# A change to a kernel

A Trainium2 kernel in raw Bass. Each change is traced through the code before it is run; then its result is given, and at the end why.

## The inputs

From the reference program:

~~~python
kernel_name = 'mk_vit_tower_cls_d1_tok_img1024_r4_31c033'
~~~

The reference program's inputs, by name, type and shape:

~~~text
x: float32 [64, 3, 96, 96]
cls_tok: float32 [1, 1, 256]
L0_tok_W: float32 [256, 768]
L0_tok_b: float32 [256]
L0_tok_pos_embd: float32 [1, 36, 256]
L0_attn_Wq: float32 [256, 256]
L0_attn_Wk: float32 [256, 256]
L0_attn_Wv: float32 [256, 256]
L0_attn_Wo: float32 [256, 256]
L0_ffn_gate_w: float32 [16, 256]
L0_ffn_gate_bias: float32 [16]
L0_ffn_w1: float32 [16, 128, 256]
L0_ffn_w2: float32 [16, 256, 128]
L0_ffn_w3: float32 [16, 128, 256]
L0_ffn_ws1: float32 [128, 256]
L0_ffn_ws2: float32 [256, 128]
L0_ffn_ws3: float32 [128, 256]
~~~

## The kernel

This version passes the check below.

~~~python
from contextlib import ExitStack
import numpy as np
import concourse.bass as bass
from concourse import mybir
ALU = mybir.AluOpType
ACT = mybir.ActivationFunctionType
AX = mybir.AxisListType
F32 = mybir.dt.float32
F32R = mybir.dt.float32r
BF16 = mybir.dt.bfloat16
P = 128
B, N, D = 64, 37, 256
HEADS, HD = 16, 16
PC = 6
E, TOPK = 16, 4
GROUPS, TOPG = 4, 2
ITERS = 8
IMGS = B // ITERS
TOK = IMGS * N
TILES = -(-TOK // P)
ROWS = [min(P, TOK - P * t) for t in range(TILES)]
PAIRS = IMGS // 2
HG = 8
NE = E + 1
EPS = 1e-5
NEG = -1e30
SPAN = 64 + N
FILL = {"next": 1, "norm1": 1, "v": 1, "att0a": 1, "att0b": 1, "att1a": 1, "att1b": 1, "att2a": 1, "att2b": 1,
        "att3a": 1, "att3b": 1, "att4a": 1, "att4b": 1, "wo": 1, "norm2": 1, "turn2": 1,
        "route0": 1, "route1": 1, "route2": 1}
assert sum(FILL.values()) == NE + 2
SPLIT = {"turn1": (0, 1, 2), "v": (3,), "att0a": (4,), "att0b": (5,), "att1a": (6,), "att1b": (7, 8), "att2a": (9,),
         "att2b": (10, 11), "att3a": (12,), "att3b": (13, 14), "att4a": (15,), "att4b": (16,)}
assert sum(SPLIT.values(), ()) == tuple(range(NE))
def build(nc, xT, wpT, pos, bias, wqkvo, gateT, gbias, wexp, ident, causal, hmask, vmask, below, out, comb_dram):
    with ExitStack() as ctx:
        def sb(name, shape, dt=F32):
            return ctx.enter_context(nc.sbuf_tensor(name, shape, dt))
        wp_s = sb("wp_s", [P, PC, D])
        tab = sb("tab", [P, TILES, D])
        w_s = sb("w_s", [P, 4, 2, D])
        gate_s = sb("gate_s", [P, 2, E])
        gb_s = sb("gb_s", [P, TILES, E])
        wexp_h = sb("wexp_h", [P, NE, 6, P], F32R)
        wexp_l = sb("wexp_l", [P, NE, 6, P], F32R)
        id_s = sb("id_s", [P, P])
        idb_s = sb("idb_s", [P, SPAN], BF16)
        causal_s = sb("causal_s", [P, HG, N], BF16)
        hmask_s = sb("hmask_s", [P, HG])
        vmask_s = sb("vmask_s", [2 * N, 2])
        below_s = sb("below_s", [P, E, E])
        half_s = sb("half_s", [P, 1])
        eps_s = sb("eps_s", [P, 1])
        shared_s = sb("shared_s", [P, 1])
        x_s = sb("x_s", [P, PC, TOK])
        h_nat = sb("h_nat", [P, TILES, D])
        xn = sb("xn", [P, TILES, D])
        h2 = sb("h2", [P, TILES, D])
        hnT = h2[:].rearrange("p t d -> p (t d)")[:, 0:2 * TOK].rearrange("p (c t) -> p c t", c=2)
        turn = sb("turn", [P, 4 * TOK])
        tT = turn[:, 0:2 * TOK].rearrange("p (c t) -> p c t", c=2)
        v_sb = turn[0:2 * N, 0:PAIRS * D].rearrange("p (m d) -> p m d", d=D)
        st = sb("st", [P, 2, TILES, 6])
        mv = sb("mv", [P, 2, TILES, 2])
        ve = sb("ve", [P, 2, TILES])
        rstd = sb("rstd", [P, 2, TILES])
        qT = sb("qT", [P, 2, IMGS, N])
        kT = sb("kT", [P, 2, IMGS, N])
        oT = qT[:].rearrange("p g m t -> p g (m t)")
        work = sb("work", [P, 4 * HG * N + 2 * HEADS * N])
        bdk = work[:, 0:4 * HG * N].rearrange("p (g m n) -> p g m n", g=2, m=2)
        ex = work[:, 4 * HG * N:].rearrange("p (b h k) -> p b h k", b=2, h=HEADS)
        ecmp = work[:, 0:2 * TILES * E * E].rearrange("p (s t e f) -> p s t e f", s=2, t=TILES, e=E)
        causal_f = work[:, 0:HG * N].rearrange("p (h k) -> p h k", h=HG)
        tmp = sb("tmp", [P, 12 * P])
        th, s1, us, gs = (tmp[:, TOK * n:TOK * n + TOK] for n in range(4))
        bdv = sb("bdv", [2 * N, IMGS, D])
        nmax = sb("nmax", [P, 2, HEADS])
        rsum = sb("rsum", [P, 2, HEADS])
        rinv = sb("rinv", [P, 2, HEADS])
        ptT = sb("ptT", [2 * N, 8, 2, N])
        lg = sb("lg", [P, TILES, E])
        lg1 = sb("lg1", [P, TILES, E])
        sc = sb("sc", [P, TILES, E])
        biased = sb("biased", [P, TILES, E])
        gmax = sb("gmax", [P, TILES, GROUPS])
        gcmp = sb("gcmp", [P, 2, TILES, GROUPS, GROUPS])
        grank = sb("grank", [P, TILES, GROUPS])
        keep = sb("keep", [P, TILES, GROUPS])
        kneg = sb("kneg", [P, TILES, GROUPS])
        sm = sb("sm", [P, TILES, E])
        rank = sb("rank", [P, TILES, E])
        comb = sb("comb", [P, TILES, E])
        combT = sb("combT", [E, TOK])
        x_h = sb("x_h", [P, 2, 2, TOK], F32R)
        x_l = sb("x_l", [P, 2, 2, TOK], F32R)
        h2T = sb("h2T", [P, 2, 2, TOK])
        cb = sb("cb", [P, 2, 2, TOK])
        raw = [a.rearrange("p (c q) -> p c q", c=6) for a in
               (tmp[:, 0:6 * P], tmp[:, 6 * P:12 * P], cb[:].rearrange("p b e t -> p (b e t)")[:, 0:6 * P],
                h2T[:].rearrange("p b c t -> p (b c t)")[:, 0:6 * P])]
        SLOTS = len(raw)
        g_h = sb("g_h", [P, 2, TOK], F32R)
        g_l = sb("g_l", [P, 2, TOK], F32R)
        yo = sb("yo", [P, 2, TOK])
        front = [ctx.enter_context(nc.psum_tensor(f"front{b}", [P, 512], F32)) for b in range(4)]
        ps_h1, ps_h3, ps_y0, ps_y1 = (ctx.enter_context(nc.psum_tensor(n, [P, 512], F32))
                                      for n in ("ps_h1", "ps_h3", "ps_y0", "ps_y1"))
        names = """x_in w_in raw_in0 raw_in1 raw_in2 raw_in3 raw_h raw_l0 raw_l1 tab_sum init
        banks_zero wp_in table_in v_ok v_in patched h_ok h_stat h_agg h_var h_rstd xn_ok xT_ps hnT_ok qk_ps qk_ok v_ps bdv_ok
        bdk0 bdk1 s_ps s_max s_sub s_exp s_sum s_inv s_norm pt_ps pt_ok o_ps o_ok
        wo_ps h2_ok h2_stat h2_agg h2_var h2_rstd x2_ok t2_ps t2_ok xh_ok xl_ok lg_ps lg_exp
        route_step comb_ok ct_ps ct_ok cb_stored cb_in0 cb_in1
        h1_ps h3_ps th_ok s1_ok u_ok y_out g_ok gh_ok gl_ok y_ps yo_ok stored""".split()
        S = {n: ctx.enter_context(nc.semaphore(n)) for n in names}
        block = ctx.enter_context(nc.Block())
        TABLE_LOADS = 3
        CONST_LOADS = 7
        INITS = 6
        ROUTE_STEPS = 18
        PATCH_BANKS = (2, 3, 0)
        def tile(t):
            return slice(P * t, P * t + ROWS[t])
        def parity(buf, i):
            return buf[:, bass.ds(i % 2, 1)].rearrange("p b c t -> p (b c) t")
        def passes(slot):
            before = 0
            for name, n in FILL.items():
                if name == slot:
                    return range(before - 1, before - 1 + n)
                before += n
            return range(0)
        @block.sync
        def _(sp):
            sp.dma_start(wp_s[:], wpT).then_inc(S["wp_in"], 16)
            for dst, src in ((tab[:], pos), (h2[:], bias), (id_s[:], ident)):
                sp.dma_start(dst, src).then_inc(S["table_in"], 16)
            for dst, src in ((w_s[:], wqkvo), (causal_f, causal), (hmask_s[:], hmask), (vmask_s[:], vmask), (gate_s[:], gateT),
                             (gb_s[:], gbias), (below_s[:], below)):
                sp.dma_start(dst, src).then_inc(S["w_in"], 16)
            def load_experts(es):
                for e in es:
                    if e >= SLOTS:
                        sp.wait_ge(S[f"raw_l{e % 2}"], (e - SLOTS) // 2 + 1)
                    sp.dma_start(raw[e % SLOTS], wexp[:, e]).then_inc(S[f"raw_in{e % SLOTS}"], 16)
            def values(i):
                sp.wait_ge(S["v_ok"], (i + 1) * PAIRS)
                for r in range(2):
                    for im in range(2):
                        sp.dma_start(bdv[N * r:N * r + N].rearrange("t (p m) d -> t p m d", m=2)[:, :, im],
                                     v_sb[N * im:N * im + N]).then_inc(S["v_in"], 16)
            def next_images(i):
                sp.wait_ge(S["patched"], (i + 1) * TILES)
                sp.dma_start(x_s[:], xT[bass.ds(i + 1, 1)].rearrange("i p c t -> p (i c) t")) \
                    .then_inc(S["x_in"], 16)
            def weights_rows(i, first):
                sp.wait_ge(S["ct_ok"], i + 1)
                sp.dma_start(comb_dram[bass.ds(i, 1)].rearrange("i e t -> (i e) t"), combT[:]) \
                    .then_inc(S["cb_stored"], 16)
                if not first:
                    sp.wait_ge(S["yo_ok"], i)
                    sp.dma_start(out[:, :, bass.ds((i - 1) * TOK, TOK)], yo[:]).then_inc(S["stored"], 16)
                sp.wait_ge(S["cb_stored"], (i + 1) * 16)
            def spread(i, q, first):
                if q >= 2:
                    sp.wait_ge(S["g_ok"], i * NE + 2 * q - 1)
                elif not first:
                    sp.wait_ge(S["g_ok"], (i - 1) * NE + NE - 2 + 2 * q)
                src = comb_dram[bass.ds(i, 1), 2 * q:2 * q + 2].rearrange("i e t -> i (e t)")
                sp.dma_start(cb[:, q % 2].rearrange("p e t -> p (e t)"), src.to_broadcast([P, 2 * TOK])) \
                    .then_inc(S[f"cb_in{q % 2}"], 16)
            def iteration(i, first, more):
                weights_rows(i, first)
                for q in range(2):
                    spread(i, q, first)
                values(i + 1)
                if more:
                    next_images(i + 1)
                for q in range(2, E // 2):
                    spread(i, q, first)
            sp.sem_inc(S["stored"], 16)
            load_experts(range(SLOTS + 2))
            values(0)
            load_experts(range(SLOTS + 2, NE))
            next_images(0)
            for odd in range(2):
                sp.wait_ge(S[f"raw_l{odd}"], (NE + 1 - odd) // 2)
            iteration(0, True, True)
            with sp.Fori(1, ITERS - 2) as i:
                iteration(i, False, True)
            iteration(ITERS - 2, False, False)
            weights_rows(ITERS - 1, False)
            for q in range(E // 2):
                spread(ITERS - 1, q, False)
            for slot in range(2):
                sp.wait_ge(S[f"cb_in{slot}"], 16 * ITERS * E // 4)
            sp.wait_ge(S["yo_ok"], ITERS)
            sp.dma_start(out[:, :, (ITERS - 1) * TOK:ITERS * TOK], yo[:]).then_inc(S["stored"], 16)
            sp.wait_ge(S["stored"], 16 * (ITERS + 1))
        @block.gpsimd
        def _(pool):
            pool.memset(half_s[:], -0.5).then_inc(S["init"], 1)
            pool.memset(eps_s[:], EPS).then_inc(S["init"], 1)
            pool.memset(shared_s[:], 0.5).then_inc(S["init"], 1)
            pool.wait_ge(S["init"], INITS)
            pool.wait_ge(S["w_in"], 16 * CONST_LOADS)
            def weigh(j, k):
                pool.wait_ge(S["u_ok"], j * NE + k + 1)
                if k >= 1:
                    q = (k - 1) // 2
                    pool.wait_ge(S[f"cb_in{q % 2}"], 16 * (j * (E // 4) + q // 2 + 1))
                if k >= 1:
                    pool.wait_ge(S["gl_ok"], j * NE + k)
                weights = cb[:, (k - 1) // 2 % 2, (k - 1) % 2] if k else shared_s[:].to_broadcast([P, TOK])
                pool.tensor_tensor(gs, us, weights, ALU.mult).then_inc(S["g_ok"], 1)
            def experts(j, slot):
                if j is None:
                    for e in SPLIT.get(slot, ()):
                        if e % 2 == 0:
                            pool.wait_ge(S["raw_h"], e + 1)
                            pool.tensor_tensor(wexp_l[:, e], raw[e % SLOTS], wexp_h[:, e].bitcast(F32),
                                               ALU.subtract).then_inc(S["raw_l0"], 1)
                else:
                    for k in passes(slot):
                        if k + 1 < NE:
                            weigh(j, k + 1)
                    if slot == "route2":
                        pool.wait_ge(S["y_out"], j + 1)
                        pool.tensor_tensor(yo[:], yo[:], parity(h2T, j), ALU.add).then_inc(S["yo_ok"], 1)
            def rstds(i, which, tiles, agg, var, done):
                for t in tiles:
                    r = ROWS[t]
                    pool.wait_ge(S[agg], i * TILES + t + 1)
                    pool.tensor_tensor(ve[0:r, which, t:t + 1], mv[0:r, which, t, 1:2], eps_s[0:r],
                                       ALU.add).then_inc(S[var], 1)
                    pool.wait_ge(S[var], i * TILES + t + 1)
                    pool.tensor_tensor(rstd[0:r, which, t:t + 1], ve[0:r, which, t:t + 1], half_s[0:r],
                                       ALU.pow).then_inc(S[done], 1)
            def iteration(i, j, more):
                for slot in ("norm1", "turn1"):
                    experts(j, slot)
                def heads_apart(p):
                    if p == 0:
                        pool.wait_ge(S["qk_ok"], i * 4 + 4)
                    else:
                        pool.wait_ge(S["s_ps"], i * PAIRS + p)
                    pool.tensor_tensor(
                        bdk[:, 1].rearrange("p m (h k) -> p m h k", h=HG),
                        kT[:, 1, 2 * p:2 * p + 2, None, :].to_broadcast([P, 2, HG, N]),
                        hmask_s[:, None, :, None].to_broadcast([P, 2, HG, N]),
                        ALU.mult).then_inc(S["bdk1"], 1)
                heads_apart(0)
                experts(j, "v")
                for p in range(PAIRS + 1):
                    if p + 1 < PAIRS:
                        heads_apart(p + 1)
                    experts(j, f"att{p}a")
                    if p < PAIRS:
                        pool.wait_ge(S["s_inv"], i * PAIRS + p + 1)
                        pool.tensor_tensor(ex[0:SPAN, p % 2], ex[0:SPAN, p % 2],
                                           rinv[0:SPAN, p % 2, :, None].to_broadcast([SPAN, HEADS, N]),
                                           ALU.mult).then_inc(S["s_norm"], 1)
                    experts(j, f"att{p}b")
                experts(j, "wo")
                rstds(i, 1, range(TILES), "h2_agg", "h2_var", "h2_rstd")
                for slot in ("norm2", "turn2", "route0", "route1"):
                    experts(j, slot)
                if more:
                    rstds(i + 1, 0, range(2), "h_agg", "h_var", "h_rstd")
                experts(j, "route2")
                experts(i, "next")
                if more:
                    rstds(i + 1, 0, range(2, TILES), "h_agg", "h_var", "h_rstd")
            rstds(0, 0, range(TILES), "h_agg", "h_var", "h_rstd")
            iteration(0, None, True)
            with pool.Fori(1, ITERS - 1) as i:
                iteration(i, i - 1, True)
            iteration(ITERS - 1, ITERS - 2, False)
            for slot in list(FILL)[1:]:
                experts(ITERS - 1, slot)
        @block.scalar
        def _(act):
            act.dma_start(x_s[:], xT[0]).then_inc(S["x_in"], 16)
            def experts(j, slot):
                if j is None:
                    for e in SPLIT.get(slot, ()):
                        act.wait_ge(S[f"raw_in{e % SLOTS}"], 16 * (e // SLOTS + 1))
                        act.activation(wexp_h[:, e], raw[e % SLOTS], ACT.Copy).then_inc(S["raw_h"], 1)
                else:
                    for k in passes(slot):
                        if k + 1 < NE:
                            act.wait_ge(S["h1_ps"], j * NE + k + 2)
                            if k >= 0:
                                act.wait_ge(S["s1_ok"], j * NE + k + 1)
                            act.activation(th, ps_h1[:, 0:TOK], ACT.Tanh, scale=0.5).then_inc(S["th_ok"], 1)
                        if 0 <= k < NE:
                            act.wait_ge(S["g_ok"], j * NE + k + 1)
                            if k >= 2:
                                act.wait_ge(S["y_ps"], j * NE + k - 1)
                            act.activation(g_h[:, k % 2], gs, ACT.Copy).then_inc(S["gh_ok"], 1)
                    if slot == "route2":
                        act.wait_ge(S["y_ps"], (j + 1) * NE)
                        act.wait_ge(S["stored"], 16 * (j + 1))
                        act.activation(yo[:, 0], ps_y0[:, 0:TOK], ACT.Copy)
                        act.activation(yo[:, 1], ps_y1[:, 0:TOK], ACT.Copy).then_inc(S["y_out"], 1)
            def iteration(i, j):
                experts(j, "norm1")
                for t in range(TILES):
                    act.wait_ge(S["xT_ps"], i * TILES + t + 1)
                    act.activation(hnT[:, :, tile(t)],
                                   front[2 + t % 2][:, 0:2 * P].rearrange("p (c t) -> p c t", c=2)[:, :, 0:ROWS[t]],
                                   ACT.Copy).then_inc(S["hnT_ok"], 1)
                experts(j, "turn1")
                for n in range(4):
                    g, is_k = divmod(n, 2)
                    act.wait_ge(S["qk_ps"], i * 4 + n + 1)
                    act.activation((kT if is_k else qT)[:, g], front[n][:, 0:TOK].rearrange("p (m t) -> p m t", t=N),
                                   ACT.Copy, scale=1.0 if is_k else HD ** -0.5).then_inc(S["qk_ok"], 1)
                for p in range(PAIRS):
                    act.wait_ge(S["v_ps"], i * PAIRS + p + 1)
                    act.activation(v_sb[:, p], front[p][0:2 * N, 0:D], ACT.Copy).then_inc(S["v_ok"], 1)
                experts(j, "v")
                for p in range(PAIRS + 1):
                    experts(j, f"att{p}a")
                    if p < PAIRS:
                        act.wait_ge(S["s_sub"], i * PAIRS + p + 1)
                        act.activation(ex[0:SPAN, p % 2], ex[0:SPAN, p % 2], ACT.Exp).then_inc(S["s_exp"], 1)
                    if p >= 1:
                        q = p - 1
                        for hf in range(2):
                            act.wait_ge(S["pt_ps"], (i * PAIRS + q) * 2 + hf + 1)
                            act.activation(
                                ptT[:, 4 * hf:4 * hf + 4],
                                front[2 + hf][0:2 * N, :].rearrange("p (c m t) -> p c m t", c=4, m=2)[:, :, :, 0:N],
                                ACT.Copy).then_inc(S["pt_ok"], 1)
                    if p < PAIRS:
                        act.wait_ge(S["v_in"], (i + 1) * 64)
                        for odd in range(2):
                            vals = bdv[:, 2 * p:2 * p + 2].rearrange("t m (g o d) -> t (m g) o d", o=2, d=HD)[:, :, odd]
                            act.activation(vals, vals, ACT.Copy, scale=vmask_s[:, odd:odd + 1]).then_inc(S["bdv_ok"], 1)
                    experts(j, f"att{p}b")
                experts(j, "wo")
                experts(j, "norm2")
                if j is None:
                    act.wait_ge(S["raw_l1"], NE // 2)
                for t in range(TILES):
                    act.wait_ge(S["t2_ps"], i * TILES + t + 1)
                    turned = front[2 + t % 2][:].rearrange("p (c t) -> p c t", c=4)[:, :, 0:ROWS[t]]
                    act.activation(tT[:, :, tile(t)], turned[:, 2:4], ACT.Copy).then_inc(S["t2_ok"], 1)
                    act.activation(parity(h2T, i)[:, :, tile(t)], turned[:, 0:2], ACT.Copy).then_inc(S["t2_ok"], 1)
                act.wait_ge(S["w_in"], 16 * CONST_LOADS)
                act.wait_ge(S["t2_ok"], (i + 1) * TILES * 2)
                act.activation(parity(x_h, i), tT, ACT.Copy).then_inc(S["xh_ok"], 1)
                experts(j, "turn2")
                act.wait_ge(S["lg_ps"], i + 1)
                act.activation(lg[:], front[0][:, 0:TILES * E].rearrange("p (t e) -> p t e", e=E), ACT.Exp,
                               scale=-1.0).then_inc(S["lg_exp"], 1)
                for slot in ("route0", "route1", "route2"):
                    experts(j, slot)
                experts(i, "next")
                act.wait_ge(S["ct_ps"], i + 1)
                act.activation(combT[:], front[1][0:E, 0:TOK], ACT.Copy).then_inc(S["ct_ok"], 1)
            iteration(0, None)
            with act.Fori(1, ITERS) as i:
                iteration(i, i - 1)
            for slot in list(FILL)[1:]:
                experts(ITERS - 1, slot)
        @block.vector
        def _(dve):
            for b in front:
                dve.memset(b[:], 0.0).then_inc(S["banks_zero"], 1)
            dve.memset(xn[:], 0.0).then_inc(S["init"], 1)
            dve.wait_ge(S["table_in"], 16 * TABLE_LOADS)
            dve.tensor_tensor(tab[:], tab[:], h2[:], ALU.add).then_inc(S["tab_sum"], 1)
            dve.wait_ge(S["w_in"], 16 * CONST_LOADS)
            dve.tensor_copy(idb_s[:], id_s[:, 0:SPAN]).then_inc(S["init"], 1)
            dve.tensor_copy(causal_s[:], causal_f).then_inc(S["init"], 1)
            dve.wait_ge(S["tab_sum"], 1)
            def experts(j, slot):
                if j is None:
                    for e in SPLIT.get(slot, ()):
                        if e % 2 == 1:
                            dve.wait_ge(S["raw_h"], e + 1)
                            dve.tensor_tensor(wexp_l[:, e], raw[e % SLOTS], wexp_h[:, e].bitcast(F32),
                                              ALU.subtract).then_inc(S["raw_l1"], 1)
                    return
                for k in passes(slot):
                    if k + 1 < NE:
                        dve.wait_ge(S["th_ok"], j * NE + k + 2)
                        if k >= 0:
                            dve.wait_ge(S["u_ok"], j * NE + k + 1)
                        dve.scalar_tensor_tensor(s1, th, 1.0, ps_h1[:, 0:TOK], ALU.add,
                                                 ALU.mult).then_inc(S["s1_ok"], 1)
                    if 0 <= k < NE:
                        dve.wait_ge(S["gh_ok"], j * NE + k + 1)
                        if k >= 2:
                            dve.wait_ge(S["y_ps"], j * NE + k - 1)
                        dve.tensor_tensor(g_l[:, k % 2], gs, g_h[:, k % 2].bitcast(F32),
                                          ALU.subtract).then_inc(S["gl_ok"], 1)
                    if k + 1 < NE:
                        dve.wait_ge(S["s1_ok"], j * NE + k + 2)
                        dve.wait_ge(S["h3_ps"], j * NE + k + 2)
                        if k >= 0:
                            dve.wait_ge(S["g_ok"], j * NE + k + 1)
                        dve.tensor_tensor(us, s1, ps_h3[:, 0:TOK],
                                          ALU.mult).then_inc(S["u_ok"], 1)
            def norm_stats(i, t, which, bank, ps, other, res, pre):
                r = ROWS[t]
                dve.wait_ge(S[ps], i * TILES + t + 1)
                dve.tensor_tensor(res[0:r, t], front[bank][0:r, 0:D], other[0:r, t],
                                  ALU.add).then_inc(S[pre + "_ok"], 1)
                dve.wait_ge(S[pre + "_ok"], i * TILES + t + 1)
                dve.bn_stats(st[0:r, which, t], res[0:r, t]).then_inc(S[pre + "_stat"], 1)
                dve.wait_ge(S["w_in"], 16 * CONST_LOADS)
                dve.wait_ge(S[pre + "_stat"], i * TILES + t + 1)
                dve.bn_aggr(mv[0:r, which, t], st[0:r, which, t]).then_inc(S[pre + "_agg"], 1)
            def norm_apply(i, which, res, pre, done):
                for t in range(TILES):
                    r = ROWS[t]
                    dve.wait_ge(S[pre + "_agg"], i * TILES + t + 1)
                    dve.wait_ge(S[pre + "_rstd"], i * TILES + t + 1)
                    dve.tensor_scalar(xn[0:r, t], res[0:r, t], mv[0:r, which, t, 0:1],
                                      rstd[0:r, which, t:t + 1], ALU.subtract, ALU.mult).then_inc(S[done], 1)
            def embed_stats(i, t):
                norm_stats(i, t, 0, PATCH_BANKS[t], "patched", tab, h_nat, "h")
            def embed_apply(i):
                norm_apply(i, 0, h_nat, "h", "xn_ok")
            def iteration(i, j, more):
                experts(j, "norm1")
                experts(j, "turn1")
                def heads_apart(p):
                    if p == 0:
                        dve.wait_ge(S["qk_ok"], i * 4 + 4)
                    if p >= 1:
                        dve.wait_ge(S["s_ps"], i * PAIRS + p)
                    dve.tensor_tensor(
                        bdk[:, 0].rearrange("p m (h k) -> p m h k", h=HG),
                        kT[:, 0, 2 * p:2 * p + 2, None, :].to_broadcast([P, 2, HG, N]),
                        hmask_s[:, None, :, None].to_broadcast([P, 2, HG, N]),
                        ALU.mult).then_inc(S["bdk0"], 1)
                heads_apart(0)
                experts(j, "v")
                for p in range(PAIRS + 1):
                    if p < PAIRS:
                        dve.wait_ge(S["s_ps"], i * PAIRS + p + 1)
                        for g in range(2):
                            a = dve.tensor_reduce(nmax[0:SPAN, p % 2, HG * g:HG * g + HG],
                                                  front[g][0:SPAN, 0:HG * N].rearrange("p (h k) -> p h k", h=HG),
                                                  AX.X, ALU.max, negate=True)
                        a.then_inc(S["s_max"], 1)
                        dve.wait_ge(S["s_max"], i * PAIRS + p + 1)
                        if p >= 2:
                            dve.wait_ge(S["pt_ps"], (i * PAIRS + p - 1) * 2)
                        for g in range(2):
                            a = dve.tensor_tensor(
                                ex[0:SPAN, p % 2, HG * g:HG * g + HG],
                                front[g][0:SPAN, 0:HG * N].rearrange("p (h k) -> p h k", h=HG),
                                nmax[0:SPAN, p % 2, HG * g:HG * g + HG, None].to_broadcast([SPAN, HG, N]), ALU.add)
                        a.then_inc(S["s_sub"], 1)
                    experts(j, f"att{p}a")
                    if p + 1 < PAIRS:
                        heads_apart(p + 1)
                    if p < PAIRS:
                        dve.wait_ge(S["s_exp"], i * PAIRS + p + 1)
                        dve.tensor_reduce(rsum[0:SPAN, p % 2], ex[0:SPAN, p % 2], AX.X,
                                          ALU.add).then_inc(S["s_sum"], 1)
                        dve.wait_ge(S["s_sum"], i * PAIRS + p + 1)
                        dve.reciprocal(rinv[0:SPAN, p % 2], rsum[0:SPAN, p % 2]).then_inc(S["s_inv"], 1)
                    experts(j, f"att{p}b")
                    if p >= 1:
                        q = p - 1
                        dve.wait_ge(S["o_ps"], i * PAIRS + q + 1)
                        dve.tensor_copy(oT[:, :, 2 * N * q:2 * N * (q + 1)],
                                        front[2][:, 0:4 * N].rearrange("p (g t) -> p g t", g=2)) \
                            .then_inc(S["o_ok"], 1)
                experts(j, "wo")
                for t in range(TILES):
                    norm_stats(i, t, 1, t % 2, "wo_ps", h_nat, h2, "h2")
                norm_apply(i, 1, h2, "h2", "x2_ok")
                experts(j, "norm2")
                dve.wait_ge(S["w_in"], 16 * CONST_LOADS)
                dve.wait_ge(S["xh_ok"], i + 1)
                dve.tensor_tensor(parity(x_l, i), tT, parity(x_h, i).bitcast(F32),
                                  ALU.subtract).then_inc(S["xl_ok"], 1)
                experts(j, "turn2")
                r = i * ROUTE_STEPS
                dve.wait_ge(S["lg_exp"], i + 1)
                dve.tensor_scalar(lg1[:], lg[:], 1.0, None, ALU.add).then_inc(S["route_step"], 1)
                dve.wait_ge(S["route_step"], r + 1)
                dve.reciprocal(sc[:], lg1[:]).then_inc(S["route_step"], 1)
                dve.wait_ge(S["route_step"], r + 2)
                dve.tensor_tensor(biased[:], sc[:], gb_s[:], ALU.add).then_inc(S["route_step"], 1)
                dve.wait_ge(S["route_step"], r + 3)
                by_group = biased[:].rearrange("p t (g k) -> p (t g) k", g=GROUPS)
                dve.tensor_reduce(gmax[:].rearrange("p t g -> p (t g)"), by_group, AX.X, ALU.max).then_inc(S["route_step"], 1)
                dve.wait_ge(S["route_step"], r + 4)
                mine = gmax[:, :, :, None].to_broadcast([P, TILES, GROUPS, GROUPS])
                other = gmax[:, :, None, :].to_broadcast([P, TILES, GROUPS, GROUPS])
                lower = below_s[:, None, 0:GROUPS, 0:GROUPS].to_broadcast([P, TILES, GROUPS, GROUPS])
                dve.tensor_tensor(gcmp[:, 0], other, mine, ALU.is_gt)
                dve.tensor_tensor(gcmp[:, 1], other, mine, ALU.is_equal).then_inc(S["route_step"], 1)
                dve.wait_ge(S["route_step"], r + 5)
                dve.tensor_tensor(gcmp[:, 1], gcmp[:, 1], lower, ALU.mult).then_inc(S["route_step"], 1)
                dve.wait_ge(S["route_step"], r + 6)
                dve.tensor_tensor(gcmp[:, 0], gcmp[:, 0], gcmp[:, 1], ALU.add).then_inc(S["route_step"], 1)
                dve.wait_ge(S["route_step"], r + 7)
                dve.tensor_reduce(grank[:], gcmp[:, 0], AX.X, ALU.add).then_inc(S["route_step"], 1)
                dve.wait_ge(S["route_step"], r + 8)
                if j is not None and more:
                    embed_stats(i + 1, 0)
                experts(j, "route0")
                dve.tensor_scalar(keep[:], grank[:], float(TOPG), None, ALU.is_lt).then_inc(S["route_step"], 1)
                dve.wait_ge(S["route_step"], r + 9)
                dve.tensor_scalar(kneg[:], keep[:], -1.0, -NEG, ALU.add, ALU.mult).then_inc(S["route_step"], 1)
                dve.wait_ge(S["route_step"], r + 10)
                masked = sm[:].rearrange("p t (g k) -> p (t g) k", g=GROUPS)
                shape = [P, TILES * GROUPS, E // GROUPS]
                dve.tensor_tensor(masked, by_group,
                                  keep[:].rearrange("p t g -> p (t g)")[:, :, None].to_broadcast(shape), ALU.mult).then_inc(S["route_step"], 1)
                dve.wait_ge(S["route_step"], r + 11)
                dve.tensor_tensor(masked, masked,
                                  kneg[:].rearrange("p t g -> p (t g)")[:, :, None].to_broadcast(shape), ALU.add).then_inc(S["route_step"], 1)
                dve.wait_ge(S["route_step"], r + 12)
                experts(j, "route1")
                mine = sm[:, :, :, None].to_broadcast([P, TILES, E, E])
                other = sm[:, :, None, :].to_broadcast([P, TILES, E, E])
                lower = below_s[:, None, 0:E, 0:E].to_broadcast([P, TILES, E, E])
                dve.tensor_tensor(ecmp[:, 0], other, mine, ALU.is_gt)
                dve.tensor_tensor(ecmp[:, 1], other, mine, ALU.is_equal).then_inc(S["route_step"], 1)
                dve.wait_ge(S["route_step"], r + 13)
                dve.tensor_tensor(ecmp[:, 1], ecmp[:, 1], lower, ALU.mult).then_inc(S["route_step"], 1)
                dve.wait_ge(S["route_step"], r + 14)
                if j is None:
                    embed_stats(i + 1, 0)
                if more:
                    embed_stats(i + 1, 1)
                dve.tensor_tensor(ecmp[:, 0], ecmp[:, 0], ecmp[:, 1], ALU.add).then_inc(S["route_step"], 1)
                dve.wait_ge(S["route_step"], r + 15)
                dve.tensor_reduce(rank[:], ecmp[:, 0], AX.X, ALU.add).then_inc(S["route_step"], 1)
                dve.wait_ge(S["route_step"], r + 16)
                dve.tensor_scalar(rank[:], rank[:], float(TOPK), 0.5, ALU.is_lt, ALU.mult).then_inc(S["route_step"], 1)
                dve.wait_ge(S["route_step"], r + 17)
                dve.tensor_tensor(comb[:], rank[:], sc[:], ALU.mult).then_inc(S["route_step"], 1)
                experts(j, "route2")
                experts(i, "next")
                if more:
                    embed_stats(i + 1, 2)
                    embed_apply(i + 1)
            for t in range(TILES):
                embed_stats(0, t)
            embed_apply(0)
            iteration(0, None, True)
            with dve.Fori(1, ITERS - 1) as i:
                iteration(i, i - 1, True)
            iteration(ITERS - 1, ITERS - 2, False)
            for slot in list(FILL)[1:]:
                experts(ITERS - 1, slot)
        @block.tensor
        def _(pe):
            def patch(t):
                for c in range(PC):
                    m = pe.matmul(front[PATCH_BANKS[t]][0:ROWS[t], 0:D], x_s[:, c, tile(t)], wp_s[:, c],
                                  start=(c == 0), stop=(c == PC - 1))
                m.then_inc(S["patched"], 1)
            pe.wait_ge(S["banks_zero"], len(front))
            pe.wait_ge(S["x_in"], 16)
            pe.wait_ge(S["wp_in"], 16)
            for t in range(TILES):
                patch(t)
            pe.wait_ge(S["w_in"], 16 * CONST_LOADS)
            pe.wait_ge(S["init"], INITS)
            def split_product(o, stat_h, stat_l, mov_h, mov_l, first, last):
                pe.matmul(o, stat_h, mov_h, start=first, stop=False)
                pe.matmul(o, stat_h, mov_l, start=False, stop=False)
                return pe.matmul(o, stat_l, mov_h, start=False, stop=last)
            def up(j, k):
                for w, o in ((0, ps_h1), (1, ps_h3)):
                    if k >= 1 and w == 0:
                        pe.wait_ge(S["s1_ok"], j * NE + k)
                    if k >= 1 and w == 1:
                        pe.wait_ge(S["u_ok"], j * NE + k)
                    for d in range(2):
                        c = 2 * w + d
                        m = split_product(o[:, 0:TOK], wexp_h[:, k, c], wexp_l[:, k, c],
                                          parity(x_h, j)[:, d], parity(x_l, j)[:, d], d == 0, d == 1)
                    m.then_inc(S["h3_ps" if w else "h1_ps"], 1)
            def down(j, k):
                pe.wait_ge(S["gl_ok"], j * NE + k + 1)
                for d, o in ((0, ps_y0), (1, ps_y1)):
                    m = split_product(o[:, 0:TOK], wexp_h[:, k, 4 + d], wexp_l[:, k, 4 + d],
                                      g_h[:, k % 2], g_l[:, k % 2], k == 0, k == NE - 1)
                m.then_inc(S["y_ps"], 1)
            def experts(j, slot):
                if j is None:
                    return
                for k in passes(slot):
                    if k == -1:
                        pe.wait_ge(S["xl_ok"], j + 1)
                    if k + 1 < NE:
                        up(j, k + 1)
                    if 1 <= k <= NE:
                        down(j, k - 1)
            def iteration(i, j, more):
                experts(j, "norm1")
                for t in range(TILES):
                    pe.wait_ge(S["xn_ok"], i * TILES + t + 1)
                    if t >= 2:
                        pe.wait_ge(S["hnT_ok"], i * TILES + t - 1)
                    for c in range(2):
                        m = pe.transpose(front[2 + t % 2][:, P * c:P * c + P], xn[:, t, P * c:P * c + P], id_s[:])
                    m.then_inc(S["xT_ps"], 1)
                experts(j, "turn1")
                pe.wait_ge(S["hnT_ok"], (i + 1) * TILES)
                for n in range(4):
                    g, is_k = divmod(n, 2)
                    if n == 1 and j is not None:
                        pe.wait_ge(S["ct_ok"], i)
                    for c in range(2):
                        m = pe.matmul(front[n][:, 0:TOK], w_s[:, is_k, c, P * g:P * g + P], hnT[:, c],
                                      start=(c == 0), stop=(c == 1))
                    m.then_inc(S["qk_ps"], 1)
                for p in range(PAIRS):
                    pe.wait_ge(S["qk_ok"], i * 4 + p + 1)
                    for c in range(2):
                        m = pe.matmul(front[p][0:2 * N, 0:D], hnT[:, c, 2 * N * p:2 * N * (p + 1)], w_s[:, 2, c],
                                      start=(c == 0), stop=(c == 1))
                    m.then_inc(S["v_ps"], 1)
                experts(j, "v")
                for p in range(PAIRS + 1):
                    if p < PAIRS:
                        pe.wait_ge(S["bdk0"], i * PAIRS + p + 1)
                        pe.wait_ge(S["bdk1"], i * PAIRS + p + 1)
                        if p == 0:
                            pe.wait_ge(S["v_ok"], (i + 1) * PAIRS)
                        else:
                            pe.wait_ge(S["s_sub"], i * PAIRS + p)
                        for g in range(2):
                            pe.matmul(front[g][0:SPAN, 0:HG * N], idb_s[:], causal_s[:].rearrange("k h q -> k (h q)"),
                                      start=True, stop=False)
                            for im in range(2):
                                m = pe.matmul(front[g][64 * im:64 * im + N, 0:HG * N], qT[:, g, 2 * p + im],
                                              bdk[:, g, im], start=False, stop=True)
                        m.then_inc(S["s_ps"], 1)
                    experts(j, f"att{p}a")
                    if p >= 1:
                        q = p - 1
                        pe.wait_ge(S["s_norm"], i * PAIRS + q + 1)
                        if q >= 1:
                            pe.wait_ge(S["o_ok"], i * PAIRS + q)
                        for hf in range(2):
                            for c in range(4):
                                h = 8 * hf + 2 * c
                                m = pe.transpose(front[2 + hf][0:2 * N, P * c:P * c + SPAN],
                                                 ex[0:SPAN, q % 2, h:h + 2].rearrange("p h k -> p (h k)"),
                                                 id_s[0:SPAN, 0:SPAN])
                            m.then_inc(S["pt_ps"], 1)
                    experts(j, f"att{p}b")
                    if p >= 1:
                        pe.wait_ge(S["bdv_ok"], (i * PAIRS + q + 1) * 2)
                        for hf in range(2):
                            pe.wait_ge(S["pt_ok"], (i * PAIRS + q) * 2 + hf + 1)
                            for im in range(2):
                                for c in range(4):
                                    col = 2 * N * hf + N * im
                                    m = pe.matmul(front[2][32 * c:32 * c + 32, col:col + N],
                                                  bdv[:, 2 * q + im, P * hf + 32 * c:P * hf + 32 * c + 32],
                                                  ptT[:, 4 * hf + c, im], start=True, stop=True)
                        m.then_inc(S["o_ps"], 1)
                experts(j, "wo")
                pe.wait_ge(S["o_ok"], (i + 1) * PAIRS)
                for t in range(TILES):
                    if t >= 2:
                        pe.wait_ge(S["h2_ok"], i * TILES + t - 1)
                    for c in range(2):
                        m = pe.matmul(front[t % 2][0:ROWS[t], 0:D], oT[:, c, tile(t)], w_s[:, 3, c],
                                      start=(c == 0), stop=(c == 1))
                    m.then_inc(S["wo_ps"], 1)
                experts(j, "norm2")
                for t in range(TILES):
                    pe.wait_ge(S["x2_ok"], i * TILES + t + 1)
                    if t >= 2:
                        pe.wait_ge(S["t2_ok"], (i * TILES + t - 1) * 2)
                    for c in range(4):
                        src = h2 if c < 2 else xn
                        m = pe.transpose(front[2 + t % 2][:, P * c:P * c + P], src[:, t, P * (c % 2):P * (c % 2) + P],
                                         id_s[:])
                    m.then_inc(S["t2_ps"], 1)
                experts(j, "turn2")
                pe.wait_ge(S["t2_ok"], (i + 1) * TILES * 2)
                for t in range(TILES):
                    for c in range(2):
                        m = pe.matmul(front[0][0:ROWS[t], E * t:E * t + E], tT[:, c, tile(t)], gate_s[:, c],
                                      start=(c == 0), stop=(c == 1))
                m.then_inc(S["lg_ps"], 1)
                if more:
                    pe.wait_ge(S["x_in"], (i + 2) * 16)
                    patch(0)
                experts(j, "route0")
                if more:
                    patch(1)
                experts(j, "route1")
                if more:
                    pe.wait_ge(S["lg_exp"], i + 1)
                    patch(2)
                experts(j, "route2")
                experts(i, "next")
                pe.wait_ge(S["route_step"], (i + 1) * ROUTE_STEPS)
                for t in range(TILES):
                    m = pe.transpose(front[1][0:E, tile(t)], comb[0:ROWS[t], t], id_s[0:ROWS[t], 0:ROWS[t]])
                m.then_inc(S["ct_ps"], 1)
            iteration(0, None, True)
            with pe.Fori(1, ITERS - 1) as i:
                iteration(i, i - 1, True)
            iteration(ITERS - 1, ITERS - 2, False)
            for slot in list(FILL)[1:]:
                experts(ITERS - 1, slot)
def _lay_out(inp):
    def rows(a):
        return np.ascontiguousarray(a.reshape(-1, P, a.shape[-1]).transpose(1, 0, 2))
    def tiled(a):
        full = np.zeros((TILES * P, a.shape[-1]), a.dtype)
        full[:TOK] = a
        return np.ascontiguousarray(full.reshape(TILES, P, -1).transpose(1, 0, 2))
    x = inp["x"]
    G = x.shape[-1] // 16
    patches = x.reshape(B, 3, G, 16, G, 16).transpose(1, 3, 5, 0, 2, 4).reshape(PC * P, B, G * G)
    xT = np.zeros((PC * P, B, N), x.dtype)
    xT[:, :, 1:] = patches
    xT = xT.reshape(PC, P, ITERS, TOK).transpose(2, 1, 0, 3)
    pos = np.concatenate([inp["cls_tok"][0], inp["L0_tok_pos_embd"][0]])
    bias = np.zeros((N, D), x.dtype)
    bias[1:] = inp["L0_tok_b"]
    wqkvo = np.stack([rows(inp["L0_attn_" + n]) for n in ("Wq", "Wk", "Wv", "Wo")], axis=1)
    w1 = np.concatenate([inp["L0_ffn_ws1"][None], inp["L0_ffn_w1"]])
    w3 = np.concatenate([inp["L0_ffn_ws3"][None], inp["L0_ffn_w3"]])
    w2 = np.concatenate([inp["L0_ffn_ws2"][None], inp["L0_ffn_w2"]])
    up = np.stack([w1, w3], axis=1).reshape(NE, 2, P, 2, P).transpose(4, 0, 1, 3, 2).reshape(P, NE, 4, P)
    down = w2.transpose(2, 0, 1).reshape(P, NE, 2, P)
    ch = np.arange(D)
    causal = np.zeros((P, N))
    causal[:N] = causal[64:SPAN] = np.where(np.arange(N)[None, :] > np.arange(N)[:, None], NEG, 0.0)
    return {
        "xT": xT, "wpT": rows(inp["L0_tok_W"].T), "pos": tiled(np.tile(pos, (IMGS, 1))),
        "bias": tiled(np.tile(bias, (IMGS, 1))), "wqkvo": wqkvo, "gateT": rows(inp["L0_ffn_gate_w"].T),
        "gbias": np.broadcast_to(inp["L0_ffn_gate_bias"], (P, TILES, E)), "wexp": np.concatenate([up, down], axis=2),
        "ident": np.eye(P, dtype=np.float32),
        "causal": np.repeat(causal[:, None], HG, axis=1).astype(np.float32),
        "hmask": (np.arange(P)[:, None] // HD == np.arange(HG)).astype(np.float32),
        "vmask": (np.arange(2 * N)[:, None] // N == np.arange(2)).astype(np.float32),
        "below": np.broadcast_to(np.tri(E, k=-1, dtype=np.float32), (P, E, E)),
    }
def kernel(**inputs):
    import concourse.bacc as _bacc
    from concourse.bass_utils import run_bass_kernel_spmd as _run
    nc = _bacc.Bacc("TRN2", target_bir_lowering=False, num_devices=1)
    laid = _lay_out({k: np.asarray(v) for k, v in inputs.items()})
    arrays, args = {}, []
    for name, a in laid.items():
        a = np.ascontiguousarray(a)
        arrays[f"in_{name}_dram"] = a
        args.append(nc.dram_tensor(f"in_{name}_dram", a.shape, mybir.dt.from_np(a.dtype), kind="ExternalInput").ap())
    args.append(nc.dram_tensor("out_dram", (P, 2, B * N), F32, kind="ExternalOutput").ap())
    args.append(nc.dram_tensor("token_weights", (ITERS, E, TOK), F32, kind="Internal").ap())
    build(nc, *args)
    r = _run(nc, [arrays], core_ids=[0])
    got = r.results[0]["out_dram"]
    return np.ascontiguousarray(got.transpose(2, 1, 0)).reshape(B, N, D)
~~~

## The check

Each version is built for the chip and then run in the instruction-level simulator with its race detector on. The run must end, and the outputs must be finite and agree with the reference within bounds. A version can fail by a data race, a semaphore race, a deadlock, NaN or inf, wrong values, a read of memory that it has not written, or a refusal by the build. The simulator fills memory that was never written with NaN and refuses most reads of bytes that still belong to an earlier tile.

## Change 1, to the kernel above

~~~diff
--- before.py
+++ after.py
@@ -29,8 +29,7 @@
         "att3a": 1, "att3b": 1, "att4a": 1, "att4b": 1, "wo": 1, "norm2": 1, "turn2": 1,
         "route0": 1, "route1": 1, "route2": 1}
 assert sum(FILL.values()) == NE + 2
-SPLIT = {"turn1": (0, 1, 2), "v": (3,), "att0a": (4,), "att0b": (5,), "att1a": (6,), "att1b": (7, 8), "att2a": (9,),
-         "att2b": (10, 11), "att3a": (12,), "att3b": (13, 14), "att4a": (15,), "att4b": (16,)}
+SPLIT = {'turn1': (0, 1, 2), 'v': (3,), 'att0b': (4,), 'att1b': (5, 6), 'att2b': (7, 8), 'att3b': (9, 10), 'att4b': (11, 12), 'norm2': (13,), 'turn2': (14,), 'route0': (15, 16)}
 assert sum(SPLIT.values(), ()) == tuple(range(NE))
 def build(nc, xT, wpT, pos, bias, wqkvo, gateT, gbias, wexp, ident, causal, hmask, vmask, below, out, comb_dram):
     with ExitStack() as ctx:
@@ -97,8 +96,7 @@
         h2T = sb("h2T", [P, 2, 2, TOK])
         cb = sb("cb", [P, 2, 2, TOK])
         raw = [a.rearrange("p (c q) -> p c q", c=6) for a in
-               (tmp[:, 0:6 * P], tmp[:, 6 * P:12 * P], cb[:].rearrange("p b e t -> p (b e t)")[:, 0:6 * P],
-                h2T[:].rearrange("p b c t -> p (b c t)")[:, 0:6 * P])]
+               (tmp[:, 0:6 * P], tmp[:, 6 * P:12 * P], cb[:].rearrange("p b e t -> p (b e t)")[:, 0:6 * P])]
         SLOTS = len(raw)
         g_h = sb("g_h", [P, 2, TOK], F32R)
         g_l = sb("g_l", [P, 2, TOK], F32R)
@@ -106,7 +104,7 @@
         front = [ctx.enter_context(nc.psum_tensor(f"front{b}", [P, 512], F32)) for b in range(4)]
         ps_h1, ps_h3, ps_y0, ps_y1 = (ctx.enter_context(nc.psum_tensor(n, [P, 512], F32))
                                       for n in ("ps_h1", "ps_h3", "ps_y0", "ps_y1"))
-        names = """x_in w_in raw_in0 raw_in1 raw_in2 raw_in3 raw_h raw_l0 raw_l1 tab_sum init
+        names = """x_in w_in raw_in0 raw_in1 raw_in2 raw_h raw_l tab_sum init
         banks_zero wp_in table_in v_ok v_in patched h_ok h_stat h_agg h_var h_rstd xn_ok xT_ps hnT_ok qk_ps qk_ok v_ps bdv_ok
         bdk0 bdk1 s_ps s_max s_sub s_exp s_sum s_inv s_norm pt_ps pt_ok o_ps o_ok
         wo_ps h2_ok h2_stat h2_agg h2_var h2_rstd x2_ok t2_ps t2_ok xh_ok xl_ok lg_ps lg_exp
@@ -141,7 +139,7 @@
             def load_experts(es):
                 for e in es:
                     if e >= SLOTS:
-                        sp.wait_ge(S[f"raw_l{e % 2}"], (e - SLOTS) // 2 + 1)
+                        sp.wait_ge(S["raw_l"], e - SLOTS + 1)
                     sp.dma_start(raw[e % SLOTS], wexp[:, e]).then_inc(S[f"raw_in{e % SLOTS}"], 16)
             def values(i):
                 sp.wait_ge(S["v_ok"], (i + 1) * PAIRS)
@@ -181,10 +179,10 @@
             sp.sem_inc(S["stored"], 16)
             load_experts(range(SLOTS + 2))
             values(0)
-            load_experts(range(SLOTS + 2, NE))
+            load_experts(range(SLOTS + 2, 2 * SLOTS))
             next_images(0)
-            for odd in range(2):
-                sp.wait_ge(S[f"raw_l{odd}"], (NE + 1 - odd) // 2)
+            load_experts(range(2 * SLOTS, NE))
+            sp.wait_ge(S["raw_l"], NE)
             iteration(0, True, True)
             with sp.Fori(1, ITERS - 2) as i:
                 iteration(i, False, True)
@@ -216,10 +214,9 @@
             def experts(j, slot):
                 if j is None:
                     for e in SPLIT.get(slot, ()):
-                        if e % 2 == 0:
-                            pool.wait_ge(S["raw_h"], e + 1)
-                            pool.tensor_tensor(wexp_l[:, e], raw[e % SLOTS], wexp_h[:, e].bitcast(F32),
-                                               ALU.subtract).then_inc(S["raw_l0"], 1)
+                        pool.wait_ge(S["raw_h"], e + 1)
+                        pool.tensor_tensor(wexp_l[:, e], raw[e % SLOTS], wexp_h[:, e].bitcast(F32),
+                                           ALU.subtract).then_inc(S["raw_l"], 1)
                 else:
                     for k in passes(slot):
                         if k + 1 < NE:
@@ -341,8 +338,6 @@
                     experts(j, f"att{p}b")
                 experts(j, "wo")
                 experts(j, "norm2")
-                if j is None:
-                    act.wait_ge(S["raw_l1"], NE // 2)
                 for t in range(TILES):
                     act.wait_ge(S["t2_ps"], i * TILES + t + 1)
                     turned = front[2 + t % 2][:].rearrange("p (c t) -> p c t", c=4)[:, :, 0:ROWS[t]]
@@ -378,11 +373,6 @@
             dve.wait_ge(S["tab_sum"], 1)
             def experts(j, slot):
                 if j is None:
-                    for e in SPLIT.get(slot, ()):
-                        if e % 2 == 1:
-                            dve.wait_ge(S["raw_h"], e + 1)
-                            dve.tensor_tensor(wexp_l[:, e], raw[e % SLOTS], wexp_h[:, e].bitcast(F32),
-                                              ALU.subtract).then_inc(S["raw_l1"], 1)
                     return
                 for k in passes(slot):
                     if k + 1 < NE:
~~~

### Trace

1. The diff, in order.
 - `SPLIT`: the expert indices 4 to 16 move to other slots. `norm2` gets 13, `turn2` gets 14, `route0` gets 15 and 16. The `att*a` slots get none.
 - `raw`: the fourth buffer, over `h2T`, is gone, so `SLOTS` is 3: tmp 0:768, tmp 768:1536, and cb.
 - `names`: `raw_in3`, `raw_l0` and `raw_l1` go, and `raw_l` comes.
 - SP `load_experts`: waits on `raw_l` >= e - SLOTS + 1.
 - SP prologue: loads 0..4, then `values(0)`, load 5, `next_images(0)`, loads 6..16, and `raw_l` >= 17.
 - Pool `experts(None, slot)`: takes every e and increments `raw_l`.
 - ACT: the `raw_l1` wait before the `h2T` copies is removed.
 - DVE: the odd subtractions are removed.

2. The assert `sum(SPLIT.values(), ()) == tuple(range(NE))`: (0,1,2),(3),(4),(5,6),(7,8),(9,10),(11,12),(13),(14),(15,16) gives 0..16 in order. Every key is a slot that both ACT and Pool call with j None: `turn1`, `v`, `att0b` to `att4b`, `norm2`, `turn2`, `route0`. All seventeen are cast and subtracted.

3. Names: `raw_in{e % SLOTS}` now yields 0, 1 and 2, all listed. No line still reads `raw_l0`, `raw_l1` or `raw_in3`. Only Pool increments `raw_l`, in its own order, so each value names one expert. No space is added.

4. Can a raw slot be reloaded too early? The load of e waits `raw_l` >= e - 2, so e - 3, the slot's last user, has been subtracted. That subtraction waited `raw_h` >= e - 2, so its cast is done too. e=3 waits 1, e=9 waits 7, e=16 waits 14. The reload is ordered.

5. Does a cycle form in the first iteration?
 - Loads 0..2 need nothing. `turn1` gives `raw_l` 3, so loads 3 and 4 go.
 - `values(0)` waits `v_ok` >= 4. ACT reaches those copies after `turn1`, which needs only experts 0..2.
 - ACT waits `v_in` >= 64 before `att0b`; SP issues those DMAs without needing anything from `att0b`.
 - Load 5 needs `raw_l` 3. `next_images(0)` needs `patched` 3, met by the opening patches. Load 6 needs `raw_l` 4, from slot `v`.
 - `att4b` takes 11 and 12: load 12 needs `raw_l` 10, which is expert 9 in `att3b`.
 - `route0` takes 15 and 16: load 16 needs `raw_l` 14, which is expert 13 in `norm2`.
 - PE needs `x_in` >= 32 before `patch(0)`, given by `next_images(0)`, which waits on none of the late experts.
 No cycle.

6. The removed ACT wait: `h2T` was raw slot 3, and `parity(h2T, 0)` is written in the `t2` loop. With `h2T` out of `raw`, no DMA, cast or subtraction touches it. That removal closes.

7. cb: raw slot 2 holds experts 2, 5, 8, 11 and 14. The first `spread` write into cb comes after `sp.wait_ge(S["raw_l"], NE)`, so all seventeen reads are complete. Closed.

8. tmp: raw slots 0 and 1 share bytes with `th` (0:296), `s1` (296:592), `us` (592:888) and `gs` (888:1184). Expert 15 lies in slot 0 (15 % 3), tmp 0:768. Expert 16 lies in slot 1, tmp 768:1536. The last Pool reads of these are now in `route0`. First new writer: ACT in `experts(0, "next")`, pass k = -1: `act.wait_ge(S["h1_ps"], 1)`, then `act.activation(th, ps_h1[:, 0:TOK], ACT.Tanh, scale=0.5)`. Does that wait imply that Pool finished expert 15?

9. Chain behind `h1_ps` = 1. PE increments it in `up(0, 0)`. Before that PE waits in turn: `t2_ok` >= 6, `x_in` >= 32, `lg_exp` >= 1, and `xl_ok` >= 1 at k == -1.
 - `xl_ok` comes from DVE after `xh_ok`; ACT gives `xh_ok` before slot `turn2`.
 - `lg_exp` comes from ACT after the `turn2` cast but before `route0`.
 - `x_in` 32 comes from `next_images(0)`, issued before load 6.
 The latest Pool increment any of these carries is `h2_rstd`, through `xn` and `x2_ok`. Pool issues `rstds(0, 1, ...)` before slot `norm2`, so this covers experts 0..12 only.

10. ACT's own waits: in `route0` it waits `raw_in0` >= 96 for expert 15 and `raw_in1` >= 96 for expert 16. The load of 16 waited `raw_l` >= 14, so ACT learns that experts 0..13 are subtracted. Nothing tells it about 15. Between the cast of 16 and `th` there is only the `h1_ps` wait; `route1` and `route2` are empty for j None.

11. So Pool's `pool.tensor_tensor(wexp_l[:, 15], raw[0], ...)` starts once `raw_h` >= 16, reads tmp 0:768, and is unordered against ACT's write of tmp 0:296. The Trainium skill (the architecture overview) says the engines run in parallel and synchronize only through semaphores. In the earlier arrangement the last subtraction was in `att4b`; Pool's even ones preceded `h2_rstd` and DVE's odd ones preceded `x2_ok`, so both reached `h1_ps`. The new late slots leave that chain.

12. DVE does the same to further bytes. In `next` it writes `s1` (296:592, inside slot 0) after `th_ok` >= 1, and `us` (592:888) after `s1_ok` and `h3_ps`. `us` overlaps slot 1 in 768:888, read by Pool for expert 16. Does DVE's routing code wait on Pool? `embed_stats(1, t)` waits on `patched`, `h_ok` and `h_stat`; the `h_rstd` wait is in `embed_apply(1)`, after `next`. The `route_step` waits are DVE's own. No order there either.

13. `gs` is written by Pool itself after its subtractions, and in between, in `rstds(1, 0, range(2), ...)`, Pool waits on its own `h_var` increment, given by an instruction later than them. Expert weights 15 and 16 reach PE only at `up(0, 15)`, which waits `u_ok` >= 15; DVE's instruction there waited `g_ok` >= 14 from Pool, later than `route0`. `up(0, 0)` reads `wexp_l[:, 0]`, covered by `h2_rstd`. These reads close.

14. Weighing: names, loads, cb, `h2T` and weight reads hold, and no deadlock was found. What stays open includes tmp reuse at the end of iteration 0: ACT's `th` against Pool's read of `raw[0]` for expert 15 first, then DVE's `s1` and `us` against experts 15 and 16. The missing order is present on every schedule, though whether bytes are actually spoiled depends on timing. The race detector is expected to report a data race before any values are compared.

Verdict before the run: it fails with a data race (chance of passing: 5 in 100).

### Result

The version failed with a data race.

~~~text
RaceCondition: Single-core race (core 0)
WRITE(tmp) without proper synchronization with prior op READ(tmp) which is Pool instruction #44, but this WRITE is only synchronized with Pool instructions through #42.
Prior Instruction I-364 :  PL TensorTensor wait:S[raw_h]>=16 out=[dt.float32r@wexp_l_set+11520:[[13056, 128], [1, 768]]] in=[dt.float32@tmp_set:[[1536, 128], [1, 768]], dt.float32@wexp_h_set+11520:[[13056, 128], [1, 768]]] op=AluOpType.subtract  update:S[raw_l]++1
Current Instruction I-864 : ACT Activation wait:S[h1_ps]>=1 out=[dt.float32@tmp_set:[[1536, 128], [1, 296]]] in=[dt.float32@ps_h1_set:[[512, 128], [1, 296]], 0, 0.5, 0] func=ActivationFunctionType.Tanh  update:S[th_ok]++1
~~~

## Trying a fix

Steps 8 to 11 found this: I-864 is ACT's `th` write waiting only `h1_ps` >= 1, and I-364 is Pool's read of `raw[0]` for expert 15 (`raw_h` >= 16). ACT must wait `raw_l` >= `NE` before `next`; `th_ok` then orders step 12's `s1` and `us` writes too.

~~~diff
--- before.py
+++ after.py
@@ -353,4 +353,6 @@
                 for slot in ("route0", "route1", "route2"):
                     experts(j, slot)
+                if j is None:
+                    act.wait_ge(S["raw_l"], NE)
                 experts(i, "next")
                 act.wait_ge(S["ct_ps"], i + 1)
~~~

The seventeenth `raw_l` increment follows both late Pool reads, so `th` comes after them, and DVE's writes come after `th_ok`. The new risk is a deadlock: Pool reaches `route0` before any wait on this `th`, its casts are already issued by ACT, and loads 15 and 16 need only `raw_l` 13 and 14. No cycle appears. `raw_l` stays at 17 afterwards, so later iterations need nothing. A hidden second race elsewhere is the remaining doubt. Chance of passing: 93 in 100.

The patched version passed the check.

The pass confirms that ACT's wait for `raw_l` >= 17 supplies the missing order; the patched version was not run on a chip. It cures the fault and keeps the new `SPLIT` and three raw slots. It gives up only letting `th` overlap the last subtractions, once. By the code, the same wait on PE before `up(0, 0)` would also order the writes, through `h1_ps`; no run tested that.

## Why change 1 failed

The rule is that a wait covers a reader only if its chain carries that reader's own increment, or a later increment that implies the read is complete, since engines synchronize only through semaphores, as the Trainium skill's architecture overview states. In the original kernel all subtractions ended in `att4b`, before `h2_rstd` (Pool) or `x2_ok` (DVE), and both fed the chain. Change 1 puts the reads of experts 15 and 16 in `route0`, later than every Pool increment that the chain behind `th` carries. A chip could write `th` over expert 15's raw weights before Pool reads them; no chip run shows it (not run).

The trace in hindsight. The trace's verdict was right. Steps 9 to 11 decided it. Step 13 is false in a detail: "reach PE only at `up(0, 15)`, which waits `u_ok` >= 15". The first product there, `w == 0`, reads `wexp_l` under `s1_ok` >= 15; the `u_ok` wait comes after it. That `s1` write waited `u_ok` >= 14, whose instruction waited `g_ok` >= 13, still after Pool's `route0`, so the doubt closes. Step 12's further pairs, DVE's `s1` and `us`, are ordered in the patched version through `th_ok`. The patched version's pass also supports steps 5 to 7.

To carry over. When work that reads a shared scratch buffer is moved to later slots, follow the first new writer's waits back to an increment that the last reader gives, or that implies it is done; a wait that used to imply completion may now cover only the earlier readers.
